# A change to a kernel

A Trainium2 kernel in raw Bass. Each change is traced through the code before it is run; then its result is given, and at the end why.

## The inputs

From the reference program:

~~~python
kernel_name = 'mk_perceiver_d4_seqx_r8_0d1e4b'
~~~

The reference program's inputs, by name, type and shape:

~~~text
x: float32 [16, 64, 256]
ctx_2048: float32 [16, 128, 256]
mask_BxS2_bf1: bool [16, 128]
mask_1xSxS2_ff0: float32 [1, 64, 128]
L0_xattn_Wq: float32 [256, 256]
L0_xattn_bq: float32 [256]
L0_xattn_Wkv: float32 [256, 512]
L0_xattn_bkv: float32 [512]
L0_xattn_Wp: float32 [256, 256]
L0_xattn_bp: float32 [256]
L0_attn_W_Q: float32 [16, 256, 128]
L0_attn_W_K: float32 [16, 256, 128]
L0_attn_W_V: float32 [16, 256, 128]
L0_attn_W_O: float32 [16, 128, 256]
L0_attn_b_Q: float32 [16, 128]
L0_attn_b_K: float32 [16, 128]
L0_attn_b_V: float32 [16, 128]
L0_attn_b_O: float32 [256]
L0_ffn_SU_ug: float32 [256]
L0_ffn_SU_dp: float32 [1024]
L0_ffn_Wscale_ug: float32 [2048]
L0_ffn_Wscale_dp: float32 [256]
L0_ffn_W_up: float32 [1024, 256]
L0_ffn_W_gate: float32 [1024, 256]
L0_ffn_W_down: float32 [256, 1024]
L1_xattn_Wq: float32 [256, 256]
L1_xattn_Wk: float32 [256, 64]
L1_xattn_Wv: float32 [256, 64]
L1_xattn_Wo: float32 [256, 256]
L1_attn_W_in: float32 [256, 1216]
L1_attn_W_out: float32 [512, 256]
L1_attn_dt_bias: float32 [64]
L1_attn_A_log: float32 [64]
L1_attn_D_param: float32 [64]
L1_attn_B_bias: float32 [64, 64]
L1_attn_C_bias: float32 [64, 64]
L1_attn_rope_freqs: float32 [64, 32]
L1_attn_norm_w: float32 [512]
L1_ffn_w_gate: float32 [1024, 256]
L1_ffn_w_up: float32 [1024, 256]
L1_ffn_w_down: float32 [256, 1024]
L2_xattn_Wq: float32 [256, 2048]
L2_xattn_bq: float32 [2048]
L2_xattn_Wk: float32 [256, 512]
L2_xattn_bk: float32 [512]
L2_xattn_Wv: float32 [256, 512]
L2_xattn_bv: float32 [512]
L2_xattn_Wo: float32 [2048, 256]
L2_xattn_qn_w: float32 [128]
L2_xattn_kn_w: float32 [128]
L2_attn_qkv_w: float32 [16, 48]
L2_attn_conv_w0: float32 [8, 1, 3, 3]
L2_attn_conv_b0: float32 [8]
L2_attn_conv_w1: float32 [8, 1, 3, 3]
L2_attn_conv_b1: float32 [8]
L2_attn_proj_w: float32 [16, 16]
L2_attn_proj_b: float32 [16]
L2_attn_ln_w: float32 [16]
L2_attn_ln_b: float32 [16]
L2_ffn_gate_w: float32 [8, 256]
L2_ffn_w1: float32 [8, 352, 256]
L2_ffn_w2: float32 [8, 256, 176]
L3_xattn_ln_w: float32 [256]
L3_xattn_ln_b: float32 [256]
L3_xattn_wq: float32 [2048, 256]
L3_xattn_wq_scale: float32 []
L3_xattn_q_in_scale: float32 [256]
L3_xattn_wqx: float32 [2048, 256]
L3_xattn_wqx_scale: float32 []
L3_xattn_qx_in_scale: float32 [256]
L3_xattn_wk: float32 [1024, 256]
L3_xattn_wk_scale: float32 []
L3_xattn_k_in_scale: float32 [256]
L3_xattn_wv: float32 [1024, 256]
L3_xattn_wv_scale: float32 []
L3_xattn_v_in_scale: float32 [256]
L3_xattn_w_kv_x: float32 [2048, 256]
L3_xattn_qln_w: float32 [128]
L3_xattn_qln_b: float32 [128]
L3_xattn_kln_w: float32 [128]
L3_xattn_kln_b: float32 [128]
L3_xattn_qxln_w: float32 [128]
L3_xattn_qxln_b: float32 [128]
L3_xattn_kxln_w: float32 [128]
L3_xattn_kxln_b: float32 [128]
L3_xattn_wproj: float32 [256, 4096]
L3_xattn_proj_w_scale: float32 []
L3_xattn_proj_in_scale: float32 []
L3_xattn_proj_smooth: float32 [4096]
L3_attn_Wq: float32 [2, 256, 256]
L3_attn_Wk: float32 [2, 256, 256]
L3_attn_Wv: float32 [2, 256, 256]
L3_attn_Wg: float32 [2, 256, 256]
L3_attn_Wo: float32 [2, 256, 256]
L3_attn_gn_gamma: float32 [2, 256]
L3_attn_gn_beta: float32 [2, 256]
L3_attn_W1: float32 [2, 256, 1024]
L3_attn_b1: float32 [2, 1024]
L3_attn_W2: float32 [2, 1024, 256]
L3_attn_b2: float32 [2, 256]
L3_attn_ln_gamma: float32 [256]
L3_attn_ln_beta: float32 [256]
L3_ffn_ln1_w: float32 [256]
L3_ffn_ln2_w: float32 [256]
L3_ffn_kv_d_w: float32 [256, 64]
L3_ffn_q_d_w: float32 [256, 64]
L3_ffn_k_u_w: float32 [64, 128]
L3_ffn_v_u_w: float32 [64, 256]
L3_ffn_q_u_w: float32 [64, 128]
L3_ffn_rope_k_w: float32 [256, 128]
L3_ffn_rope_q_w: float32 [64, 128]
L3_ffn_o_w: float32 [256, 256]
L3_ffn_sh_gate: float32 [256, 128]
L3_ffn_sh_up: float32 [256, 128]
L3_ffn_sh_down: float32 [128, 256]
L3_ffn_r_gate: float32 [7, 256, 128]
L3_ffn_r_up: float32 [7, 256, 128]
L3_ffn_r_down: float32 [7, 128, 256]
L3_ffn_router_w: float32 [256, 7]
L3_ffn_router_b: float32 [7]
~~~

## The kernel

This version passes the check below. Parts that the changes do not touch are left out, as marked.

~~~python
from contextlib import ExitStack
import numpy as np
import concourse.bass as bass
from concourse import mybir
F32 = mybir.dt.float32
BF16 = mybir.dt.bfloat16
ALU = mybir.AluOpType
ACT = mybir.ActivationFunctionType
AX_X = mybir.AxisListType.X
P = 128
B, S, D = 16, 64, 256
SC = 128
TILES = B * S // P
# ... lines 14 to 16 left out
    def __init__(self, sem, n=1, primed=False):
        self.sem, self.n, self.base = sem, n, n if primed else 0
    def value(self, t=0, k=None):
        return t * self.n + (self.base + (self.n if k is None else k))
class Order:
    def __init__(self, eng, sem, t=0):
        self.eng, self.sem, self.own, self.t, self.n, self.seen, self.last = eng, sem, t, t, 0, {}, sem
    def up(self, signal=None):
        if signal is None:
            self.n += 1
            self.last = self.sem
        else:
            self.seen[signal] = self.seen.get(signal, 0) + 1
            self.last = signal.sem
        return self.last
    def at(self, signal=None):
        return self.own * STEPS + self.n if signal is None else signal.value(self.t, self.seen[signal])
# ... lines 34 to 39 left out
    going, done = list(programs), object()
# ... lines 41 to 48 left out
def whole(program):
    for _ in program:
        pass
# ... lines 52 to 59 left out
class Layer:
    def __init__(self, nc, env, name):
        self.nc, self.env, self.name = nc, env, name
# ... lines 63 to 70 left out
        self.order = {e: self.sem(f"{e}_order") for e in ("pe", "dve", "act", "pool")}
# ... lines 72 to 77 left out
    def sb(self, name, shape, dt=F32):
        return self.ctx.enter_context(self.nc.sbuf_tensor(f"{self.name}{self.tag}_{name}", shape, dt))
    def banks(self, n):
        return [self.ctx.enter_context(self.nc.psum_tensor(f"{self.name}{self.tag}_bank{i}", [P, 512], F32)) for i in range(n)]
    def psum(self, name, shape, dt=F32):
        return self.ctx.enter_context(self.nc.psum_tensor(f"{self.name}{self.tag}_{name}", shape, dt))
# ... lines 84 to 88 left out
    def sig(self, name, n=1, primed=False):
        return Signal(self.sem(name), n, primed)
# ... lines 91 to 98 left out
def tile_of(x, t):
    return x[:, bass.ds(t, 1), :].rearrange("p a d -> p (a d)")
def flat(ap):
    return ap.rearrange("p a d -> p (a d)")
class Norm:
    def __init__(self, L, name, eps, centred=True, primed=False):
        self.L, self.eps = L, eps
# ... lines 106 to 112 left out
    def vector(self, o, x):
        v = self.L.nc.vector
        if self.sq is None:
            v.bn_stats(self.stats[:], x).then_inc(o.up(), 1)
            o.eng.wait_ge(o.sem, o.at())
            o.eng.sem_inc(o.up(), 1)
            v.bn_aggr(self.mv[:], self.stats[:]).then_inc(o.up(self.have_var), 1)
            o.eng.wait_ge(self.have_var.sem, o.at(self.have_var))
            yield
            o.eng.wait_ge(self.have_rstd.sem, self.have_rstd.value(o.t))
            v.tensor_scalar(self.y[:], x, self.mv[:, 0:1], self.rstd[:], ALU.subtract, ALU.mult).then_inc(o.up(self.normed), 1)
            o.eng.wait_ge(self.normed.sem, o.at(self.normed))
        else:
            v.tensor_tensor(self.sq[:], x, x, ALU.mult).then_inc(o.up(), 1)
            o.eng.wait_ge(o.sem, o.at())
            v.reduce_sum(self.mv[:, 0:1], self.sq[:], AX_X).then_inc(o.up(), 1)
            o.eng.wait_ge(o.sem, o.at())
            v.tensor_scalar(self.mv[:, 1:2], self.mv[:, 0:1], 1.0 / D, None, ALU.mult).then_inc(o.up(self.have_var), 1)
            o.eng.wait_ge(self.have_var.sem, o.at(self.have_var))
            yield
            o.eng.wait_ge(self.have_rstd.sem, self.have_rstd.value(o.t))
            v.tensor_scalar(self.y[:], x, self.rstd[:], None, ALU.mult).then_inc(o.up(self.normed), 1)
            o.eng.wait_ge(self.normed.sem, o.at(self.normed))
# ... lines 136 to 149 left out
    def scalar(self, o, bank, scale=None, bias=None):
# ... lines 151 to 164 left out
        ins = nc.tensor.matmul(out, wT(c), rhs(c), start=start and n == 0, stop=stop and n == chunks - 1)
# ... lines 166 to 168 left out
        ins = nc.tensor.matmul(out, wT(c), rhs(c), start=start and c == 0, stop=stop and c == chunks - 1)
# ... lines 170 to 186 left out
    def __init__(self, L, name, keys, hd, scale, banks, q, k, v, mask=None, o_bias=None, o_factor=None, meanwhile=None, e=None, pb=None, pt=None, oT=None):
        self.L, self.keys, self.hd, self.scale, self.banks = L, keys, hd, scale, banks
# ... lines 189 to 228 left out
        for half in range(2):
# ... lines 230 to 264 left out
        for half in range(2):
# ... lines 266 to 338 left out
class NormedHeads:
    def __init__(self, L, name, normed, plain, eps, centred, banks, scratch, scales=None):
        self.L, self.normed, self.plain, self.eps, self.centred, self.banks = L, normed, plain, eps, centred, banks
        self.n, self.scales = 4 * len(normed), scales
        sb = lambda x, *shape: L.sb(f"{name}_{x}", [P, self.n, *shape])
# ... lines 344 to 346 left out
        N = len(normed)
# ... lines 348 to 368 left out
        for u, (_, scale, dst) in enumerate(self.plain):
# ... lines 370 to 381 left out
        for u, (_, weight, bias, dst) in enumerate(self.normed):
# ... lines 383 to 398 left out
        first, second = self.stats[:, :, 1:3], self.stats[:, :, 4:6]
# ... lines 400 to 436 left out
    def __init__(self, L, name, experts, inner, xT, w_in, w_out, banks, y_bank, iota, fixed=0, factor=1.0):
        self.L, self.E, self.I, self.xT, self.w_in, self.w_out = L, experts, inner, xT, w_in, w_out
# ... lines 439 to 451 left out
        self.y_ps = L.sig(f"{name}_y_ps")
# ... lines 453 to 508 left out
    def vector(self, o):
        v, I = self.L.nc.vector, self.I
        for e in range(self.E + 2):
            yield
            if e >= self.E:
                continue
            o.eng.wait_ge(self.silu.sem, self.silu.value(o.t, e + 1))
            v.scalar_tensor_tensor(out=self.act[:, e % 2, :], in0=self.hb[e % 2][:, I:2 * I], scalar=self.cw[:, e:e + 1], in1=self.sg[:, e % 2, :],
                                     op0=ALU.mult, op1=ALU.mult).then_inc(o.up(self.act_ready), 1)
class HeadPhase:
    def __init__(self, L, name, banks, fills, rows, dst, weight, bias, eps, centred=True, scale=None):
        self.L, self.banks, self.fills, self.rows, self.dst = L, banks, fills, rows, dst
        self.weight, self.bias, self.eps, self.centred, self.scale = weight, bias, eps, centred, scale
        sb = lambda x, *shape: L.sb(f"{name}_{x}", [P, 8, *shape])
# ... lines 523 to 563 left out
        last = o.up(None if self.centred or self.scale is not None else self.have_rstd)
# ... lines 565 to 586 left out
    def __init__(self, L, name, banks, fills, dst, scale=None, primed=False):
        self.L, self.banks, self.fills, self.dst, self.scale = L, banks, fills, dst, scale
# ... lines 589 to 599 left out
    def __init__(self, L, name, keys, scale, s_bank, t_bank, q, k, v, e, pb, pt, oT, mask=None, o_bias=None, o_factor=None, primed=False):
        self.L, self.keys, self.scale, self.s_bank, self.t_bank = L, keys, scale, s_bank, t_bank
# ... lines 602 to 628 left out
    def mix(self, pe, t, half):
        pe.wait_ge(self.pT_ready.sem, self.pT_ready.value(t, half + 1))
        if half:
            pe.wait_ge(self.out_taken.sem, self.out_taken.value(t, half))
        for h in range(8):
            out = self.s_bank[h // 4][:, (h % 4) * P:(h % 4 + 1) * P]
            if self.keys == S:
                ins = self.L.nc.tensor.matmul(out, self.v(half * 8 + h, 0), self.pt[:, h, :], start=True, stop=True)
            else:
                for b in range(2):
                    ins = self.L.nc.tensor.matmul(out[:, b * S:(b + 1) * S], self.v(half * 8 + h, b), self.pt[:, h, b * S:(b + 1) * S], start=True, stop=True)
        ins.then_inc(self.out_ps.sem, 1)
# ... lines 641 to 643 left out
        self.L.nc.scalar.activation(e, e, ACT.Exp, scale=1.0 if self.mask is not None else self.scale).then_inc(o.up(self.exped), 1)
# ... lines 645 to 662 left out
    def weigh(self, o, g):
        v = self.L.nc.vector
        o.eng.wait_ge(self.exped.sem, self.exped.value(o.t, g + 1))
        e = self.e[:, g, :, :]
        v.reduce_sum(self.sum[:, g, :], e, AX_X).then_inc(o.up(), 1)
        o.eng.wait_ge(o.sem, o.at())
        v.reciprocal(self.inv[:, g, :], self.sum[:, g, :]).then_inc(o.up(), 1)
        o.eng.wait_ge(o.sem, o.at())
        inv = self.inv[:, g, :].unsqueeze(2).broadcast_to([P, self.gh, self.keys])
        if self.keys == S:
            for b in range(2):
                r = slice(b * S, (b + 1) * S)
                v.tensor_tensor(self.pb[r, :, r], e[r], inv[r], ALU.mult).then_inc(o.up(self.probs if b else None), 1)
        else:
            v.tensor_tensor(self.pb[:, g * 8:(g + 1) * 8, :], e, inv, ALU.mult).then_inc(o.up(self.probs), 1)
# ... lines 678 to 685 left out
def l0_xattn(nc, env):
    H, HD, SLOT = 16, 16, 64
    HP = H // 2
# ... lines 689 to 693 left out
    with Layer(nc, env, "l0x") as L:
# ... lines 695 to 717 left out
        norm = Norm(L, "ln", 1e-5)
# ... lines 719 to 732 left out
        out_ps, o_ready, oT_ps, oT_taken, y_ps, tile_done = (L.sig(n) for n in ("out_ps", "o_ready", "oT_ps", "oT_taken", "y_ps", "tile_done"))
# ... lines 734 to 741 left out
        def _(pe):
# ... lines 743 to 747 left out
            mm = nc.tensor.matmul
# ... lines 749 to 806 left out
            def mix(t, h, before):
                if h == 0 and before:
                    pe.wait_ge(o_ready.sem, o_ready.value(t - 1))
                for j in range(KT):
                    if j % (KT // 2) == 0:
                        pe.wait_ge(pT_taken.sem, pT_taken.value(t, 2 * h + 1 + j // (KT // 2)))
                    ins = mm(o_ps[:, h * HD:(h + 1) * HD], pt[:, h % 2, j * P:(j + 1) * P], vv[:, j, h * HD:(h + 1) * HD], start=j == 0, stop=j == KT - 1)
                if h == H - 1:
                    ins.then_inc(out_ps.sem, 1)
# ... lines 816 to 862 left out
            last = TILES - 1
# ... lines 864 to 988 left out
        def _(dve):
# ... lines 990 to 1089 left out
            def tile_steps(o, t, before):
# ... lines 1091 to 1094 left out
                for i in range(H):
# ... lines 1096 to 1108 left out
                    if i == H // 2 - 3:
                        o.t = t + 1
                        normalising = norm.vector(o, tile_of(env.x, t + 1))
# ... lines 1112 to 1136 left out
def l0_attn(nc, env):
    H = 16
    with Layer(nc, env, "l0a") as L:
# ... lines 1140 to 1143 left out
        bank = L.banks(8)
        def one_of_two(n, bank):
# ... lines 1146 to 1156 left out
            y_ps, tile_done = L.sig("y_ps"), L.sig("tile_done")
            def tensor_program(pe, t):
# ... lines 1159 to 1161 left out
                for u in range(12):
                    units.before_fill(pe, t, u)
                    i, kind = u // 3, u % 3
# ... lines 1165 to 1197 left out
            def vector_program(dve, t):
# ... lines 1199 to 1203 left out
                for u in range(12):
                    if kinds[u] == "qk":
                        dve.wait_ge(units.filled.sem, units.filled.value(t, u + 1))
                        dst, bias = (qT, bq) if u % 3 == 0 else (kT, bk)
# ... lines 1208 to 1250 left out
def l0_ffn(nc, env):
# ... lines 1252 to 1254 left out
    with Layer(nc, env, "l0f") as L:
# ... lines 1256 to 1263 left out
        bank = L.banks(8)
        wd_turned, wd_ready = L.sig("wd_turned", 4), L.sig("wd_ready")
        def one_of_two(n, bank):
# ... lines 1267 to 1274 left out
            y_ps, tile_done = L.sig("y_ps"), L.sig("tile_done")
# ... lines 1276 to 1389 left out
def l1_xattn(nc, env):
    H, HD, KV = 16, 16, 4
    NEG = -3.4028234663852886e38
    with Layer(nc, env, "l1x") as L:
# ... lines 1394 to 1398 left out
        bank = L.banks(8)
        def one_of_two(n, bank):
            L.tag = str(n)
            order = L.orders()
            bias = L.sb("bias", [P, H, SC])
# ... lines 1404 to 1413 left out
            y_ps, tile_done = L.sig("y_ps"), L.sig("tile_done")
            def tensor_program(pe, t):
# ... lines 1416 to 1433 left out
                project(nc, bank[2][:, 0:D], lambda c: att.oT[:, c, :], lambda c: wo[:, c, :], DC).then_inc(y_ps.sem, 1)
            def scalar_program(act, t):
# ... lines 1436 to 1439 left out
                nc.scalar.activation(flat(kT[:]), bank[1][:], ACT.Copy).then_inc(o.up(), 1)
                nc.scalar.activation(flat(vv[:]), bank[2][:, 0:P], ACT.Copy).then_inc(o.up(kv_ready), 1)
# ... lines 1442 to 1447 left out
            def gpsimd_program(pool, t):
                o = Order(pool, order["pool"], t)
                yield from norm.pool(o)
                nc.gpsimd.tensor_tensor(bias[:], alibi[:], neg[:, bass.ds(t * 2 + n, 1), :].broadcast_to([P, H, SC]), ALU.add).then_inc(o.up(bias_ready), 1)
# ... lines 1452 to 1454 left out
            def vector_program(dve, t):
                v = nc.vector
                o = Order(dve, order["dve"], t)
                xt = tile_of(env.x, t * 2 + n)
# ... lines 1459 to 1461 left out
                for c in range(DC):
                    v.tensor_tensor(qT[:, 8 * c:8 * c + 8, :], bank[0][:, c * P:(c + 1) * P].unsqueeze(1).broadcast_to([P, 8, P]),
                                      own[:].unsqueeze(2).broadcast_to([P, 8, P]), ALU.mult).then_inc(o.up(q_ready if c else None), 1)
# ... lines 1465 to 1467 left out
                dve.wait_ge(y_ps.sem, y_ps.value(t))
# ... lines 1469 to 1501 left out
        def _(dve):
# ... lines 1503 to 1505 left out
            v.tensor_scalar(flat(neg[:]), flat(key_mask[:]), -1.0, -NEG, ALU.add, ALU.mult).then_inc(s.up(neg_ready), 1)
# ... lines 1507 to 1509 left out
def l1_attn(nc, env):
    H, HP, N = 64, 8, 64
    NG = H // 4
    INNER = H * HP
    TWO_PI = 2.0 * float(np.pi)
    MAGIC = 1.5 * 2.0 ** 23
    with Layer(nc, env, "l1a") as L:
        w_in, w_out = L.sb("w_in", [P, DC, 2 * INNER + 3 * N]), L.sb("w_out", [P, INNER // P, D])
        dt_bias, a_log, d_param = L.sb("dt_bias", [P, H]), L.sb("a_log", [P, H]), L.sb("d_param", [P, H])
        bc_bias = L.sb("bc_bias", [P, 4, NG])
        freqs, norm_w = L.sb("freqs", [H, NG, P]), L.sb("norm_w", [P, INNER // P])
        tri, upto, after = L.sb("tri", [P, P]), L.sb("upto", [P, S]), L.sb("after", [P, P])
        zs, xh, u, dx = (L.sb(n, [P, INNER]) for n in ("silu_z", "xh", "u", "dx"))
        y0, ay, ex, dt, dta = (L.sb(n, [P, H]) for n in ("dt_raw", "dt_abs", "dt_exp", "dt", "dt_a"))
        sq, ss, rs = L.sb("bc_sq", [P, 2, N]), L.sb("bc_ss", [P, 2]), L.sb("bc_rstd", [P, 2])
        bcx = L.sb("bc_spread", [P, 4, 4, 32])
        vt = L.sb("vt", [P, 4, P])
        cum = L.sb("cum", [H, P])
        turn, frac, cs, sn = (L.sb(n, [P, NG * P]) for n in ("turn", "frac", "cos", "sin"))
        v1 = [L.sb(f"v1_{i}", [P, NG, P]) for i in range(2)]
        v2 = [L.sb(f"v2_{i}", [P, NG, P]) for i in range(2)]
        r1 = [L.sb(f"r1_{i}", [P, NG, P]) for i in range(2)]
# ... lines 1532 to 1537 stand in the diff
        sig = L.sig
# ... lines 1539 to 1569 stand in the diff
            for dst, name in ((w_in, "W_in"), (dt_bias, "dt_bias"), (a_log, "A_log"), (d_param, "D_param"), (bc_bias, "bc_bias"), (freqs, "freqs"),
                              (norm_w, "norm_w"), (tri, "tri"), (upto, "upto"), (after, "after"), (w_out, "W_out")):
                sp.dma_start(dst[:], d["L1_attn_" + name]).then_inc(L.dma_in, L.loaded())
        @block.tensor
# ... lines 1574 to 1582 stand in the diff
                pe.wait_ge(norm.ready.sem, norm.ready.value(t))
                for ps, lo, n in ((bank[2], 2 * INNER, 3 * N), (bank[0], 0, INNER), (bank[1], INNER, INNER)):
                    ins = project(nc, ps[:, 0:n], lambda c: norm.yT[:, c, :], lambda c: w_in[:, c, lo:lo + n], DC)
                ins.then_inc(proj_ps.sem, 1)
            def turn_states(t):
                pe.wait_ge(bc_spread.sem, bc_spread.value(t))
                for k in range(4):
                    ins = nc.tensor.transpose(bank[3][:, k * P:(k + 1) * P], bcx[:, k, :, :].rearrange("p r n -> p (r n)"), env.ident[:])
                ins.then_inc(vt_ps.sem, 1)
                pe.wait_ge(dt_ready.sem, dt_ready.value(t))
                mm(bank[2][0:H, 256:384], dt[:], tri[:], start=True, stop=True).then_inc(cum_ps.sem, 1)
            def angles(t):
                pe.wait_ge(cum_ready.sem, cum_ready.value(t))
                pe.wait_ge(vt_ready.sem, vt_ready.value(t))
                for i in range(4):
                    for j in range(4):
                        ins = mm(phi_banks[i][:, j * P:(j + 1) * P], freqs[:, 4 * i + j, :], cum[:], start=True, stop=True)
                    ins.then_inc(phi_ps.sem, 1)
            project_in(0)
            turn_states(0)
            angles(0)
            with pe.Fori(0, TILES) as t:
                pe.wait_ge(frac_ready.sem, frac_ready.value(t))
                for r in range(2):
# ... lines 1607 to 1658 stand in the diff
            s = nc.scalar
            s.activation(a_neg[:], a_log[:], ACT.Exp).then_inc(a_exp.sem, 1)
            def soft_plus(o):
# ... lines 1662 to 1666 left out
                s.activation(ex[:], ex[:], ACT.Ln, bias=1.0).then_inc(o.up(ln1p_ready), 1)
                o.eng.wait_ge(ln1p_ready.sem, o.at(ln1p_ready))
                s.activation(xh[:], bank[1][:], ACT.Copy).then_inc(o.up(x_taken), 1)
                o.eng.wait_ge(x_taken.sem, o.at(x_taken))
            def states_out(o):
                act.wait_ge(vt_ps.sem, vt_ps.value(o.t))
                s.activation(flat(vt[:]), bank[3][:], ACT.Copy).then_inc(o.up(vt_ready), 1)
                o.eng.wait_ge(vt_ready.sem, o.at(vt_ready))
# ... lines 1675 to 1680 stand in the diff
                o.eng.wait_ge(sin_ready.sem, o.at(sin_ready))
                s.activation(turn[:], frac[:], ACT.Abs).then_inc(o.up(), 1)
                o.eng.wait_ge(o.sem, o.at())
                s.activation(cs[:], turn[:], ACT.Sin, scale=-TWO_PI, bias=env.half_pi[:]).then_inc(o.up(cos_ready), 1)
                o.eng.wait_ge(cos_ready.sem, o.at(cos_ready))
            first = Order(act, L.sem("act_first_order"))
# ... lines 1687 to 1698 stand in the diff
                        h = 16 * r + 8 * j
                        s.activation(flat(decay[:, h:h + 8, :]), bank[4 + j][:], ACT.Exp).then_inc(o.up(exp_ready if j else None), 1)
                o.t = t + 1
# ... lines 1702 to 1712 stand in the diff
        def _(pool):
            pool.wait_ge(L.dma_in, 16 * L.loads)
            g_ = nc.gpsimd
            def norms(o):
                whole(norm.pool(o))
# ... lines 1718 to 1745 stand in the diff
                pool.wait_ge(g_var.sem, g_var.value(t))
                g_.tensor_tensor(grs[:], gss[:], env.neg_half[:], ALU.pow).then_inc(o.up(g_rstd), 1)
# ... lines 1748 to 1751 left out
        def _(dve):
            v = nc.vector
            dve.wait_ge(L.dma_in, 16 * L.loads)
# ... lines 1755 to 1760 stand in the diff
            def time_steps(o):
                dve.wait_ge(proj_ps.sem, proj_ps.value(o.t))
# ... lines 1763 to 1774 left out
                for k in range(2):
                    src = bank[2][:, k * N:(k + 1) * N].rearrange("p (e n) -> p e n", e=2).unsqueeze(2).broadcast_to([P, 2, 4, 32])
                    v.tensor_scalar(bcx[:, 2 * k:2 * k + 2, :, :], src, rs[:, k:k + 1], None, ALU.mult).then_inc(o.up(bc_spread if k else None), 1)
                dve.wait_ge(ln1p_ready.sem, ln1p_ready.value(o.t))
                v.scalar_tensor_tensor(out=dt[:], in0=y0[:], scalar=0.0, in1=ex[:], op0=ALU.max, op1=ALU.add).then_inc(o.up(), 1)
                o.eng.wait_ge(o.sem, o.at())
# ... lines 1781 to 1788 stand in the diff
                    v.tensor_scalar(turn[:, c], phi_banks[i][:], MAGIC, -MAGIC, ALU.add, ALU.add).then_inc(o.up(), 1)
                    o.eng.wait_ge(o.sem, o.at())
                    v.tensor_tensor(frac[:, c], phi_banks[i][:], turn[:, c], ALU.subtract).then_inc(o.up(frac_ready if i == 3 else None), 1)
            first = Order(dve, L.sem("dve_first_order"))
# ... lines 1793 to 1840 stand in the diff
                dve.wait_ge(z_taken.sem, z_taken.value(t))
                v.scalar_tensor_tensor(out=g[:], in0=bank[6][:], scalar=float(N) ** -0.5, in1=dx[:], op0=ALU.mult, op1=ALU.add).then_inc(o.up(), 1)
                dve.wait_ge(o.sem, o.at())
                v.tensor_tensor(g[:], g[:], zs[:], ALU.mult).then_inc(o.up(), 1)
# ... lines 1845 to 1850 left out
                dve.wait_ge(g_var.sem, o.at(g_var))
# ... lines 1852 to 1857 stand in the diff
                dve.wait_ge(o.sem, o.at())
                dve.sem_inc(o.sem, o.rest())
def l1_ffn(nc, env):
# ... lines 1861 to 1863 left out
    with Layer(nc, env, "l1f") as L:
# ... lines 1865 to 1870 left out
        def one_of_two(n):
# ... lines 1872 to 1877 left out
            g_ps, u_ps = L.psum("g_ps", [P, 512]), L.psum("u_ps", [P, 512])
# ... lines 1879 to 1883 left out
            y_ps, tile_done = L.sig("y_ps"), L.sig("tile_done")
            def quantise(o, x, width, scale, inv, q, done):
# ... lines 1886 to 1896 left out
                v.tensor_scalar(q[:], r[:, 0:width], -128.0, None, ALU.max).then_inc(o.up(done), 1)
                o.eng.wait_ge(o.last, o.at(done))
            def tensor_program(pe, t):
# ... lines 1900 to 1906 left out
                for j in range(2):
# ... lines 1908 to 1910 left out
                    for w, ps in (("gate", g_ps), ("up", u_ps)):
# ... lines 1912 to 1920 left out
                project(nc, y_bank[:, 0:D], lambda c: hqT[:, c * P:(c + 1) * P], lambda c: wq["down"][:, c * D:(c + 1) * D], FC).then_inc(y_ps.sem, 1)
            def scalar_program(act, t):
# ... lines 1923 to 1930 left out
                for j in range(2):
                    yield
                    act.wait_ge(hid_ps.sem, hid_ps.value(t, j + 1))
                    s.activation(gate[:, j * 512:(j + 1) * 512], g_ps[:], ACT.Silu, scale=sc_g[:]).then_inc(o.up(gate_ready), 1)
# ... lines 1935 to 1945 left out
            def vector_program(dve, t):
                v = nc.vector
                o = Order(dve, order["dve"], t)
                xt = tile_of(env.x, t * 2 + n)
# ... lines 1950 to 1980 left out
        def _(pe):
            mm = nc.tensor.matmul
            pe.wait_ge(sums.sem, sums.value())
            mm(tiles[0]["bank"][:, 0:4], ones[:], total[:], start=True, stop=True).then_inc(total_ps.sem, 1)
# ... lines 1985 to 2012 left out
            v.tensor_scalar(ws[:], tiles[0]["bank"][:, 0:4], 1.0 / (FF * D), 1e-5, ALU.mult, ALU.add).then_inc(s.up(), 1)
# ... lines 2014 to 2025 left out
def l2_xattn(nc, env):
    H, KV = 16, 4
    with Layer(nc, env, "l2x") as L:
        wq, wk, wv, wo = L.sb("wq", [P, DC, H * P]), L.sb("wk", [P, DC, KV * P]), L.sb("wv", [P, DC, KV * P]), L.sb("wo", [P, H, D])
        bv = L.sb("bv", [P, H])
        NB = H + KV
        bias, bias_rest = L.sb("bias", [3, NB * P]), L.sb("bias_rest", [3, NB * P])
# ... lines 2033 to 2040 left out
        bank = L.banks(8)
        s_bank, t_bank, pair = bank[0:2], bank[2:4], (bank[4:6], bank[6:8])
        y_bank, ln_bank = t_bank[0][:, 0:D], t_bank[1]
        norm = Norm(L, "ln", 1e-5)
# ... lines 2045 to 2068 left out
        y_ps, tile_done = L.sig("y_ps"), L.sig("tile_done", primed=True)
# ... lines 2070 to 2176 left out
        def _(dve):
# ... lines 2178 to 2184 left out
            hi, mid, lo = bias_part
# ... lines 2186 to 2201 left out
            with dve.Fori(0, TILES) as t:
# ... lines 2203 to 2205 left out
                normalising = norm.vector(o, tile_of(env.x, t + 1))
# ... lines 2207 to 2229 left out
def l2_attn(nc, env):
    N8, C, W = 8, 16, 16
    with Layer(nc, env, "l2a") as L:
# ... lines 2233 to 2248 left out
        bank = L.banks(8)
        norm = Norm(L, "ln", 1e-5, primed=True)
        x_stored, xs_loaded, res_stored, back_loaded = (L.sem(n) for n in ("x_stored", "xs_loaded", "res_stored", "back_loaded"))
        qkv_ps, qkv_ready = L.sig("qkv_ps"), L.sig("qkv_ready", primed=True)
        row_ready, attT_ps, attT_ready, proj_ps, pr_ready = (L.sig(n) for n in ("row_ready", "attT_ps", "attT_ready", "proj_ps", "pr_ready"))
# ... lines 2254 to 2285 left out
        def mix(eng, o, branch):
            x, out, p, t = view(qkv, branch, 2 * C), view(att_v, branch, 0), sc[branch], tmp[branch]
            for k in range(8):
                eng.tensor_tensor(t[k % 2][:], p[:, :, :, k].unsqueeze(3).broadcast_to(full), x[:, :, k, :].unsqueeze(2).broadcast_to(full), ALU.mult).then_inc(o.up(), 1)
                o.eng.wait_ge(o.sem, o.at())
                eng.tensor_tensor(out, out, t[k % 2][:], ALU.add).then_inc(o.up(), 1)
            o.eng.wait_ge(o.sem, o.at())
# ... lines 2293 to 2464 left out
        bank = L.banks(8)
# ... lines 2466 to 2551 left out
        self.L = L
# ... lines 2553 to 2555 left out
    def __call__(self, o, dst, src, done=None):
# ... lines 2557 to 2570 left out
def l3_xattn(nc, env):
    H, G = 16, 8
    with Layer(nc, env, "l3x") as L:
# ... lines 2574 to 2592 left out
        bank = L.banks(8)
        s_bank, t_bank, pair = bank[0:2], bank[2:4], (bank[4:6], bank[6:8])
        y_bank, ln_bank = t_bank[0][:, 0:D], t_bank[1]
        norm, ln = Norm(L, "n", 1e-5), Norm(L, "ln", 1e-5)
        ctx_loaded = L.sig("ctx_loaded", 16)
        xq_ready, cat_ready = L.sig("xq_ready"), L.sig("cat_ready", 4)
        own_y_ps, own_y_taken, y_ps, tile_done = L.sig("own_y_ps"), L.sig("own_y_taken"), L.sig("y_ps"), L.sig("tile_done", primed=True)
# ... lines 2600 to 2606 left out
        def heads(name, n, fills, dst, weight, scale=None):
            return HeadPhase(L, name, pair[n], fills, rows_[n], dst, hw(weight + "_w"), hw(weight + "_b"), 1e-5, scale=scale)
# ... lines 2609 to 2870 left out
    LAYERS_, H, HD, FF = 2, 8, 32, 1024
# ... lines 2872 to 2878 left out
        decay, own = L.sb("decay", [P, H, P]), L.sb("own", [P, 4])
        bank = L.banks(8)
# ... lines 2881 to 3079 left out
    H, NE, I = 16, 8, 128
# ... lines 3081 to 3084 left out
        cos, sin = L.sb("cos", [P, DC, P]), L.sb("sin", [P, DC, P])
# ... lines 3086 to 3089 left out
        bank = L.banks(8)
# ... lines 3091 to 3244 left out
        env = Env()
        env.dram = dram
        env.x = ctx.enter_context(nc.sbuf_tensor("x_stream", [P, TILES + 1, D], F32))
        env.ident = ctx.enter_context(nc.sbuf_tensor("ident", [P, P], F32))
        env.neg_half = ctx.enter_context(nc.sbuf_tensor("neg_half", [P, 1], F32))
        env.euler = ctx.enter_context(nc.sbuf_tensor("euler", [P, 1], F32))
        env.eps = {e: ctx.enter_context(nc.sbuf_tensor(f"eps_{n}", [P, 1], F32)) for n, e in enumerate((1e-5, 1e-6))}
        env.half_pi = ctx.enter_context(nc.sbuf_tensor("half_pi", [P, 1], F32))
        env.ones_row = ctx.enter_context(nc.sbuf_tensor("ones_row", [1, 512], F32))
# ... lines 3254 to 3332 left out
    s_ = np.arange(S)
    up = (s_[:, None] <= s_[None, :]).astype(np.float32)
# ... lines 3335 to 3370 left out
    both = lambda fn, a: np.ascontiguousarray(np.stack([fn(a[l]) for l in range(2)], 1))
# ... lines 3372 to 3385 left out
    def place(k_rows, at, w_lat, w_rope, rope_cols=range(8)):
# ... lines 3387 to 3400 left out
    up = np.concatenate([g("sh_up")[None], g("r_up")])
# ... lines 3402 to 3423 left out
~~~

## The check

Each version is built for the chip and then run in the instruction-level simulator with its race detector on. The run must end, and the outputs must be finite and agree with the reference within bounds. A version can fail by a data race, a semaphore race, a deadlock, NaN or inf, wrong values, a read of memory that it has not written, or a refusal by the build. The simulator fills memory that was never written with NaN and refuses most reads of bytes that still belong to an earlier tile.

## Change 1, to the kernel above

~~~diff
--- before.py
+++ after.py
@@ -1532,6 +1532,9 @@
         r2 = [L.sb(f"r2_{i}", [P, NG, P]) for i in range(2)]
         steps_, decay = L.sb("steps", [P, 16, S]), L.sb("decay", [P, H, S])
         gm = L.sb("gm", [P, H, S])
+        BIG = -2.0 ** 15
+        later, same = L.sb("later", [S, 2, S], BF16), L.sb("same", [S, 8, S], BF16)
+        later_f = L.sb("later_f", [S, S])
         g, gsq, gss, grs, gT = L.sb("g", [P, INNER]), L.sb("g_sq", [P, INNER]), L.sb("g_ss", [P, 1]), L.sb("g_rstd", [P, 1]), L.sb("gT", [P, INNER // P, P])
         bank = L.banks(8)
         norm = Norm(L, "ln", 1e-5)
@@ -1539,31 +1542,14 @@
         proj_ps, z_taken, x_taken, raw_ready, ln1p_ready, dt_ready = (sig(n) for n in ("proj_ps", "z_taken", "x_taken", "raw_ready", "ln1p_ready", "dt_ready"))
         bc_var, bc_rstd, bc_spread, vt_ps, vt_ready = (sig(n) for n in ("bc_var", "bc_rstd", "bc_spread_ready", "vt_ps", "vt_ready"))
         cum_ps, cum_ready, phi_ps, frac_ready, sin_ready, cos_ready = sig("cum_ps"), sig("cum_ready"), sig("phi_ps", 4), sig("frac_ready"), sig("sin_ready"), sig("cos_ready")
-        b_ready, c_ready, steps_ready, diff_ps, exp_ready, decay_ready = sig("b_ready"), sig("c_ready"), sig("steps_ready", 2), sig("diff_ps", 4), sig("exp_ready", 4), sig("decay_ready", 4)
-        late_steps_ready, c_started, c_second = sig("late_steps_ready", 2), sig("c_started"), sig("c_second_ready")
+        roped, c_biased, steps_ready, diff_ps, exp_ready = sig("roped", 2), sig("c_biased"), sig("steps_ready", 4), sig("diff_ps", 4), sig("exp_ready", 4)
+        masks_set = sig("masks_set")
         g_ps, gm_ready, y_ps, g_var, g_rstd, g_ready = sig("g_ps", 2), sig("gm_ready", 2), sig("y_ps"), sig("g_var"), sig("g_rstd_ready"), sig("g_ready")
         gT_ps, gT_ready, out_ps, tile_done, u_ready = sig("gT_ps"), sig("gT_ready"), sig("out_ps"), sig("tile_done"), sig("u_ready")
         a_neg, a_exp = L.sb("a_neg", [P, H]), L.sig("a_exp")
         phi_banks = (bank[3], bank[4], bank[5], bank[2])
         f = lambda m: m[:].rearrange("p g t -> p (g t)")
         block = L.block()
-        def rotate(eng, o, kind, done):
-            a, b, x, y = v1[kind], v2[kind], r1[kind], r2[kind]
-            eng.tensor_tensor(f(x), f(a), cs[:], ALU.mult).then_inc(o.up(), 1)
-            eng.tensor_tensor(f(y), f(a), sn[:], ALU.mult).then_inc(o.up(), 1)
-            o.eng.wait_ge(o.sem, o.at())
-            eng.tensor_tensor(f(a), f(b), sn[:], ALU.mult).then_inc(o.up(), 1)
-            eng.tensor_tensor(f(b), f(b), cs[:], ALU.mult).then_inc(o.up(), 1)
-            o.eng.wait_ge(o.sem, o.at())
-            eng.tensor_tensor(f(x), f(x), f(a), ALU.subtract).then_inc(o.up(), 1)
-            eng.tensor_tensor(f(y), f(y), f(b), ALU.add).then_inc(o.up(), 1)
-            o.eng.wait_ge(o.sem, o.at())
-            o.eng.sem_inc(done.sem, 1)
-        def biased(eng, o, kind):
-            for e, dst in enumerate((v1[kind], v2[kind])):
-                eng.tensor_tensor(dst[:], vt[:, 2 * kind + e, :].unsqueeze(1).broadcast_to([P, NG, P]),
-                                    bc_bias[:, 2 * kind + e, :].unsqueeze(2).broadcast_to([P, NG, P]), ALU.add).then_inc(o.up(), 1)
-            o.eng.wait_ge(o.sem, o.at())
         @block.sync
         def _(sp):
             d = env.dram
@@ -1574,9 +1560,27 @@
         def _(pe):
             pe.wait_ge(L.dma_in, 16 * L.loads)
             mm = nc.tensor.matmul
+            pe.wait_ge(masks_set.sem, masks_set.value())
             def differences():
                 for j in range(2):
-                    ins = mm(bank[4 + j][:], after[:], flat(steps_[:, 8 * j:8 * j + 8, :]), start=True, stop=True)
+                    mm(bank[4 + j][:], later[:].rearrange("p b s -> p (b s)"), same[:].rearrange("p h s -> p (h s)"), start=True, stop=False)
+                    ins = mm(bank[4 + j][:], after[:], flat(steps_[:, 8 * j:8 * j + 8, :]), start=False, stop=True)
+                ins.then_inc(diff_ps.sem, 1)
+            def group_scores(half):
+                for j in range(8):
+                    for hh in range(4):
+                        for b in range(2):
+                            out = bank[hh][b * S:(b + 1) * S, j * S:(j + 1) * S]
+                            r = slice(hh * 32, (hh + 1) * 32)
+                            tok = slice(b * S, (b + 1) * S)
+                            mm(out, r1[0][r, 8 * half + j, tok], r1[1][r, 8 * half + j, tok], start=True, stop=False)
+                            ins = mm(out, r2[0][r, 8 * half + j, tok], r2[1][r, 8 * half + j, tok], start=False, stop=True)
+                ins.then_inc(g_ps.sem, 1)
+            def mix(lo, hi):
+                for h in range(lo, hi):
+                    for b in range(2):
+                        r = slice(b * S, (b + 1) * S)
+                        ins = mm(bank[6][r, h * HP:(h + 1) * HP], gm[r, h, :], u[r, h * HP:(h + 1) * HP], start=True, stop=True)
                 return ins
             def project_in(t):
                 whole(norm.tensor(pe, t, bank[7]))
@@ -1607,52 +1611,38 @@
                     pe.wait_ge(steps_ready.sem, steps_ready.value(t, r + 1))
                     if r:
                         pe.wait_ge(exp_ready.sem, exp_ready.value(t, r))
-                    differences().then_inc(diff_ps.sem, 1)
-                pe.wait_ge(b_ready.sem, b_ready.value(t))
-                pe.wait_ge(c_ready.sem, c_ready.value(t))
-                pe.wait_ge(c_second.sem, c_second.value(t))
+                    differences()
                 pe.wait_ge(z_taken.sem, z_taken.value(t))
                 pe.wait_ge(x_taken.sem, x_taken.value(t))
-                for half in range(2):
-                    if half:
-                        pe.wait_ge(late_steps_ready.sem, late_steps_ready.value(t, 2))
-                        pe.wait_ge(exp_ready.sem, exp_ready.value(t, 3))
-                        differences().then_inc(diff_ps.sem, 1)
-                        pe.wait_ge(gm_ready.sem, gm_ready.value(t, 1))
-                    for j in range(8):
-                        if half == 0 and j == 4:
-                            pe.wait_ge(late_steps_ready.sem, late_steps_ready.value(t, 1))
-                            pe.wait_ge(exp_ready.sem, exp_ready.value(t, 2))
-                            differences().then_inc(diff_ps.sem, 1)
-                        for hh in range(4):
-                            for b in range(2):
-                                out = bank[hh][b * S:(b + 1) * S, j * S:(j + 1) * S]
-                                r = slice(hh * 32, (hh + 1) * 32)
-                                tok = slice(b * S, (b + 1) * S)
-                                mm(out, r1[0][r, 8 * half + j, tok], r1[1][r, 8 * half + j, tok], start=True, stop=False)
-                                ins = mm(out, r2[0][r, 8 * half + j, tok], r2[1][r, 8 * half + j, tok], start=False, stop=True)
-                    ins.then_inc(g_ps.sem, 1)
+                pe.wait_ge(roped.sem, roped.value(t, 1))
+                group_scores(0)
+                for r in range(2, 4):
+                    pe.wait_ge(steps_ready.sem, steps_ready.value(t, r + 1))
+                    pe.wait_ge(exp_ready.sem, exp_ready.value(t, r))
+                    differences()
+                pe.wait_ge(gm_ready.sem, gm_ready.value(t, 1))
+                pe.wait_ge(roped.sem, roped.value(t, 2))
+                group_scores(1)
                 pe.wait_ge(u_ready.sem, u_ready.value(t))
+                pe.sem_inc(L.order["pe"], 1)
+                mix(0, H // 2)
                 pe.wait_ge(gm_ready.sem, gm_ready.value(t, 2))
                 project_in(t + 1)
                 pe.sem_inc(L.order["pe"], 1)
-                for h in range(H):
-                    if h == H // 4:
-                        turn_states(t + 1)
-                    if h == H // 2:
-                        angles(t + 1)
-                    if h in (H // 4, H // 2):
-                        pe.sem_inc(L.order["pe"], 1)
-                    for b in range(2):
-                        r = slice(b * S, (b + 1) * S)
-                        ins = mm(bank[6][r, h * HP:(h + 1) * HP], gm[r, h, :], u[r, h * HP:(h + 1) * HP], start=True, stop=True)
-                ins.then_inc(y_ps.sem, 1)
+                mix(H // 2, 3 * H // 4)
+                turn_states(t + 1)
+                pe.sem_inc(L.order["pe"], 1)
+                mix(3 * H // 4, H).then_inc(y_ps.sem, 1)
+                angles(t + 1)
                 pe.wait_ge(g_ready.sem, g_ready.value(t))
                 for c in range(INNER // P):
                     ins = nc.tensor.transpose(bank[7][:, c * P:(c + 1) * P], g[:, c * P:(c + 1) * P], env.ident[:])
                 ins.then_inc(gT_ps.sem, 1)
                 pe.wait_ge(gT_ready.sem, gT_ready.value(t))
                 project(nc, bank[7][:, 0:D], lambda c: gT[:, c, :], lambda c: w_out[:, c, :], INNER // P).then_inc(out_ps.sem, 1)
+            pe.wait_ge(frac_ready.sem, frac_ready.value(TILES))
+            pe.wait_ge(steps_ready.sem, steps_ready.value(TILES, 1))
+            differences()
         @block.scalar
         def _(act):
             act.wait_ge(L.dma_in, 16 * L.loads)
@@ -1675,6 +1665,11 @@
                 act.wait_ge(cum_ps.sem, cum_ps.value(o.t))
                 s.activation(cum[:], bank[2][0:H, 256:384], ACT.Copy, scale=1.0 / TWO_PI).then_inc(o.up(cum_ready), 1)
                 o.eng.wait_ge(cum_ready.sem, o.at(cum_ready))
+            def biased_c(o):
+                for e, dst in enumerate((v1[1], v2[1])):
+                    for k in range(NG):
+                        last = e and k == NG - 1
+                        s.activation(dst[:, k, :], vt[:, 2 + e, :], ACT.Identity, bias=bc_bias[:, 2 + e, k:k + 1]).then_inc(o.up(c_biased if last else None), 1)
             def sines(o):
                 act.wait_ge(frac_ready.sem, frac_ready.value(o.t))
                 s.activation(sn[:], frac[:], ACT.Sin, scale=TWO_PI).then_inc(o.up(sin_ready), 1)
@@ -1687,12 +1682,13 @@
             whole(norm.scalar(first, bank[7]))
             soft_plus(first)
             states_out(first)
+            biased_c(first)
             sines(first)
+            act.wait_ge(proj_ps.sem, proj_ps.value(0))
+            s.activation(zs[:], bank[0][:], ACT.Silu).then_inc(first.up(z_taken), 1)
+            act.wait_ge(z_taken.sem, first.at(z_taken))
             with act.Fori(0, TILES) as t:
                 o = Order(act, L.order["act"], t)
-                act.wait_ge(proj_ps.sem, proj_ps.value(t))
-                s.activation(zs[:], bank[0][:], ACT.Silu).then_inc(o.up(z_taken), 1)
-                act.wait_ge(z_taken.sem, o.at(z_taken))
                 for r in range(4):
                     act.wait_ge(diff_ps.sem, diff_ps.value(t, r + 1))
                     for j in range(2):
@@ -1702,11 +1698,17 @@
                 whole(norm.scalar(o, bank[7]))
                 soft_plus(o)
                 states_out(o)
+                act.wait_ge(roped.sem, roped.value(t))
+                biased_c(o)
                 sines(o)
                 o.t = t
                 act.wait_ge(gT_ps.sem, gT_ps.value(t))
                 for c in range(INNER // P):
                     s.activation(gT[:, c, :], bank[7][:, c * P:(c + 1) * P], ACT.Copy, scale=norm_w[:, c:c + 1]).then_inc(o.up(gT_ready if c == 3 else None), 1)
+                o.t = t + 1
+                s.activation(zs[:], bank[0][:], ACT.Silu).then_inc(o.up(z_taken), 1)
+                act.wait_ge(z_taken.sem, o.at(z_taken))
+                o.t = t
                 act.wait_ge(o.sem, o.at())
                 act.sem_inc(o.sem, o.rest())
         @block.gpsimd
@@ -1718,28 +1720,10 @@
                 pool.wait_ge(bc_var.sem, bc_var.value(o.t))
                 g_.tensor_tensor(rs[:], ss[:], env.neg_half[:].broadcast_to([P, 2]), ALU.pow).then_inc(o.up(bc_rstd), 1)
                 o.eng.wait_ge(bc_rstd.sem, o.at(bc_rstd))
-                pool.wait_ge(vt_ready.sem, vt_ready.value(o.t))
-                biased(g_, o, 1)
             first = Order(pool, L.sem("pool_first_order"))
             norms(first)
             with pool.Fori(0, TILES) as t:
                 o = Order(pool, L.order["pool"], t)
-                pool.wait_ge(dt_ready.sem, dt_ready.value(t))
-                for r in range(2):
-                    if r:
-                        pool.wait_ge(diff_ps.sem, diff_ps.value(t, r))
-                    g_.tensor_tensor(steps_[:], dta[:, 16 * r:16 * r + 16].unsqueeze(2).broadcast_to([P, 16, S]), upto[:].unsqueeze(1).broadcast_to([P, 16, S]), ALU.mult).then_inc(o.up(steps_ready), 1)
-                    pool.wait_ge(steps_ready.sem, o.at(steps_ready))
-                pool.wait_ge(cos_ready.sem, cos_ready.value(t))
-                pool.wait_ge(sin_ready.sem, sin_ready.value(t))
-                a, b, x, y = (f(m[1]) for m in (v1, v2, r1, r2))
-                g_.tensor_tensor(x, a, cs[:], ALU.mult).then_inc(o.up(), 1)
-                g_.tensor_tensor(y, a, sn[:], ALU.mult).then_inc(o.up(), 1)
-                pool.wait_ge(o.sem, o.at())
-                g_.tensor_tensor(a, b, sn[:], ALU.mult).then_inc(o.up(c_started), 1)
-                pool.wait_ge(c_started.sem, o.at(c_started))
-                g_.tensor_tensor(x, x, a, ALU.subtract).then_inc(o.up(c_ready), 1)
-                pool.wait_ge(c_ready.sem, o.at(c_ready))
                 o.t = t + 1
                 norms(o)
                 o.t = t
@@ -1755,6 +1739,12 @@
             s_ = Order(dve, L.sem("setup_order"))
             dve.wait_ge(a_exp.sem, a_exp.value())
             v.tensor_scalar(a_neg[:], a_neg[:], -1.0, None, ALU.mult).then_inc(s_.up(), 1)
+            v.tensor_tensor(later_f[:], upto[0:S, :], env.ident[0:S, 0:S], ALU.subtract).then_inc(s_.up(), 1)
+            dve.wait_ge(s_.sem, s_.at())
+            for b in range(2):
+                v.tensor_scalar(later[:, b, :], later_f[:], BIG, None, ALU.mult).then_inc(s_.up(), 1)
+            v.tensor_copy(same[:], env.ident[0:S, 0:S].unsqueeze(1).broadcast_to([S, 8, S])).then_inc(s_.up(masks_set), 1)
+            dve.wait_ge(masks_set.sem, masks_set.value())
             dve.wait_ge(s_.sem, s_.at())
             heads = lambda a: a[:].rearrange("p (h e) -> p h e", e=HP)
             per_head = lambda a: a[:].unsqueeze(2).broadcast_to([P, H, HP])
@@ -1781,8 +1771,6 @@
                 v.tensor_tensor(dta[:], dt[:], a_neg[:], ALU.mult).then_inc(o.up(dt_ready), 1)
                 o.eng.wait_ge(dt_ready.sem, o.at(dt_ready))
             def fractions(o):
-                dve.wait_ge(vt_ready.sem, vt_ready.value(o.t))
-                biased(v, o, 0)
                 for i in range(4):
                     dve.wait_ge(phi_ps.sem, phi_ps.value(o.t, i + 1))
                     c = slice(i * 512, (i + 1) * 512)
@@ -1793,48 +1781,75 @@
             whole(norm.vector(first, tile_of(env.x, 0)))
             time_steps(first)
             fractions(first)
+            def biased_b(o):
+                dve.wait_ge(vt_ready.sem, vt_ready.value(o.t))
+                for e, dst in enumerate((v1[0], v2[0])):
+                    v.tensor_tensor(dst[:], vt[:, e, :].unsqueeze(1).broadcast_to([P, NG, P]),
+                                    bc_bias[:, e, :].unsqueeze(2).broadcast_to([P, NG, P]), ALU.add).then_inc(o.up(), 1)
+                o.eng.wait_ge(o.sem, o.at())
+            def steps_of(o, r):
+                if r:
+                    dve.wait_ge(diff_ps.sem, diff_ps.value(o.t, r))
+                v.tensor_tensor(steps_[:], dta[:, 16 * r:16 * r + 16].unsqueeze(2).broadcast_to([P, 16, S]), upto[:].unsqueeze(1).broadcast_to([P, 16, S]), ALU.mult).then_inc(o.up(steps_ready), 1)
+            def rope(o, half, stage):
+                c = slice(half * NG * P // 2, (half + 1) * NG * P // 2)
+                cos, sin = cs[:, c], sn[:, c]
+                both = [tuple(f(m[kind])[:, c] for m in (v1, v2, r1, r2)) for kind in range(2)]
+                if stage == 0:
+                    for a, b, x, y in both:
+                        v.tensor_tensor(x, a, cos, ALU.mult).then_inc(o.up(), 1)
+                        v.tensor_tensor(y, a, sin, ALU.mult).then_inc(o.up(), 1)
+                    dve.wait_ge(o.sem, o.at())
+                if stage == 1:
+                    for a, b, x, y in both:
+                        v.tensor_tensor(a, b, sin, ALU.mult).then_inc(o.up(), 1)
+                        v.tensor_tensor(b, b, cos, ALU.mult).then_inc(o.up(), 1)
+                    dve.wait_ge(o.sem, o.at())
+                if stage == 2:
+                    for kind, (a, b, x, y) in enumerate(both):
+                        v.tensor_tensor(x, x, a, ALU.subtract).then_inc(o.up(), 1)
+                        v.tensor_tensor(y, y, b, ALU.add).then_inc(o.up(roped if kind else None), 1)
+                    dve.wait_ge(o.sem, o.at())
+            def begin(o):
+                dve.wait_ge(x_taken.sem, x_taken.value(o.t))
+                steps_of(o, 0)
+                v.tensor_tensor(heads(u), heads(xh), per_head(dt), ALU.mult).then_inc(o.up(u_ready), 1)
+                v.tensor_tensor(heads(dx), heads(xh), per_head(d_param), ALU.mult).then_inc(o.up(), 1)
+                dve.wait_ge(c_biased.sem, c_biased.value(o.t))
+                dve.wait_ge(cos_ready.sem, cos_ready.value(o.t))
+                dve.wait_ge(sin_ready.sem, sin_ready.value(o.t))
+                rope(o, 0, 0)
+                steps_of(o, 1)
+                rope(o, 0, 1)
+                rope(o, 0, 2)
+            def weigh(o, half):
+                dve.wait_ge(g_ps.sem, g_ps.value(o.t, half + 1))
+                dve.wait_ge(exp_ready.sem, exp_ready.value(o.t, 2 * half + 2))
+                for hh in range(4):
+                    sel = lambda a: a[:].rearrange("p (k q) t -> p k q t", q=4)[:, 8 * half:8 * half + 8, hh, :]
+                    v.tensor_tensor(sel(gm), bank[hh][:].rearrange("p (k t) -> p k t", t=S), sel(decay), ALU.mult).then_inc(o.up(gm_ready if hh == 3 else None), 1)
+            biased_b(first)
+            begin(first)
             with dve.Fori(0, TILES) as t:
                 o = Order(dve, L.order["dve"], t)
                 xt = tile_of(env.x, t)
-                dve.wait_ge(x_taken.sem, x_taken.value(t))
-                v.tensor_tensor(heads(u), heads(xh), per_head(dt), ALU.mult).then_inc(o.up(u_ready), 1)
-                dve.wait_ge(u_ready.sem, o.at(u_ready))
-                v.tensor_tensor(heads(dx), heads(xh), per_head(d_param), ALU.mult).then_inc(o.up(), 1)
-                dve.wait_ge(cos_ready.sem, cos_ready.value(t))
-                dve.wait_ge(sin_ready.sem, sin_ready.value(t))
-                rotate(v, o, 0, b_ready)
-                dve.wait_ge(c_started.sem, c_started.value(t))
-                b, y = f(v2[1]), f(r2[1])
-                v.tensor_tensor(b, b, cs[:], ALU.mult).then_inc(o.up(), 1)
-                dve.wait_ge(o.sem, o.at())
-                v.tensor_tensor(y, y, b, ALU.add).then_inc(o.up(c_second), 1)
-                dve.wait_ge(c_second.sem, o.at(c_second))
-                def steps_of(r):
-                    dve.wait_ge(diff_ps.sem, diff_ps.value(t, r))
-                    v.tensor_tensor(steps_[:], dta[:, 16 * r:16 * r + 16].unsqueeze(2).broadcast_to([P, 16, S]), upto[:].unsqueeze(1).broadcast_to([P, 16, S]), ALU.mult).then_inc(o.up(late_steps_ready), 1)
-                    dve.wait_ge(late_steps_ready.sem, o.at(late_steps_ready))
-                def causal_decay(r):
-                    dve.wait_ge(exp_ready.sem, exp_ready.value(t, r + 1))
-                    h = decay[:, 16 * r:16 * r + 16, :]
-                    v.tensor_tensor(h, h, upto[:].unsqueeze(1).broadcast_to([P, 16, S]), ALU.mult).then_inc(o.up(decay_ready), 1)
-                    dve.wait_ge(decay_ready.sem, o.at(decay_ready))
-                steps_of(2)
-                causal_decay(0)
-                causal_decay(1)
-                steps_of(3)
-                causal_decay(2)
-                for half in range(2):
-                    if half:
-                        causal_decay(3)
-                        o.t = t + 1
-                        whole(norm.vector(o, tile_of(env.x, t + 1)))
-                        o.t = t
-                    dve.wait_ge(g_ps.sem, g_ps.value(t, half + 1))
-                    for hh in range(4):
-                        sel = lambda a: a[:].rearrange("p (k q) t -> p k q t", q=4)[:, 8 * half:8 * half + 8, hh, :]
-                        v.tensor_tensor(sel(gm), bank[hh][:].rearrange("p (k t) -> p k t", t=S), sel(decay), ALU.mult).then_inc(o.up(gm_ready if hh == 3 else None), 1)
+                steps_of(o, 2)
+                rope(o, 1, 0)
+                weigh(o, 0)
+                rope(o, 1, 1)
+                steps_of(o, 3)
+                rope(o, 1, 2)
+                o.t = t + 1
+                normalising = norm.vector(o, tile_of(env.x, t + 1))
+                next(normalising)
+                o.t = t
+                weigh(o, 1)
+                o.t = t + 1
+                whole(normalising)
+                o.t = t
                 o.t = t + 1
                 time_steps(o)
+                biased_b(o)
                 fractions(o)
                 o.t = t
                 dve.wait_ge(y_ps.sem, y_ps.value(t))
@@ -1852,6 +1867,9 @@
                 dve.wait_ge(g_rstd.sem, g_rstd.value(t))
                 v.tensor_scalar(g[:], g[:], grs[:], None, ALU.mult).then_inc(o.up(g_ready), 1)
                 dve.wait_ge(g_ready.sem, o.at(g_ready))
+                o.t = t + 1
+                begin(o)
+                o.t = t
                 dve.wait_ge(out_ps.sem, out_ps.value(t))
                 v.tensor_tensor(xt, xt, bank[7][:, 0:D], ALU.add).then_inc(o.up(tile_done), 1)
                 dve.wait_ge(tile_done.sem, o.at(tile_done))
~~~

### Trace

1. Hunks in order.
   - SBUF: `BIG`, `later`, `same` (bf16) and `later_f` are new, 256 + 1024 + 256 bytes a partition.
   - Signals: `b_ready`, `c_ready`, `decay_ready`, `late_steps_ready`, `c_started` and `c_second` go. `roped` (2), `c_biased` and `masks_set` come, and `steps_ready` becomes 4.
   - PE: it waits for the masks. `differences` gets a mask matmul and its own increment, the loop is reordered, `mix` is split, `angles` follows `y_ps`, and one `differences()` follows the loop.
   - ACT: `biased_c` is new, and the Silu moves to the end of the previous tile.
   - Pool: steps, rotation and bias leave.
   - DVE: masks, all `steps_`, both rotations, `begin(t+1)` before `out_ps`, a split norm, no `causal_decay`.

2. Space. The visible tiles of this layer are near 183 KB, and `x_stream` with the shared tiles adds about 12 KB. With 1.5 KB more the sum is near 196 KB, against about 208 KiB usable. There are three fewer semaphores.

3. Mask values. `later[k,b,s]` is BIG·(upto − ident)[k,s] and `same[k,h,t]` is ident[k,t]. The product at row (b,s), column (h,t) is BIG·(upto − ident)[t,s], which is −32768 for t < s and 0 otherwise. The removed code multiplied by upto[s,t], so the same entries go to zero through exp(−32768). −32768 is exact in bf16, and the finite mask gives no NaN.

4. Mask operands. lhsT is [64,128], rhs is [64,512], both bf16 at partition 0, and the output is one full fp32 bank. The first matmul has `start=True` over all 128 partitions and 512 columns, and the second has `start=False`. By the Trainium skill's PSUM page the second accumulates where the first set the bits, and no other group opens in that bank between them.

5. Mask set-up order. The count is `a_neg` 1, `later_f` 2, wait at 2, two `later` writes 4, then `masks_set`. PE waits `masks_set.value()` = 1 before the loop; the DVE queue is FIFO, so `later` precedes `same`.

6. `steps_` on DVE. `steps_of(o, r)` waits `diff_ps.value(o.t, r)` only `if r`. Can step 0 of tile t+1 overwrite what `differences` 3 of tile t reads? `weigh(o, 1)` waits `exp_ready.value(o.t, 4)`, which ACT raises after `diff_ps` (t,4); `begin` comes later. Closed. The same wait protects `dta` before `time_steps(t+1)`.

7. Counts of `steps_ready`. `begin(first)` gives 1 and 2. Trip 0 gives 3 and 4, then 5 and 6 for tile 1. PE waits 1, 2, 3, 4, then 5. Trip 7 raises 31 and 32 and then 33. DVE then waits `diff_ps.value(8,1)` = 33 for its second step. The loop alone gives 32 increments, and the added tail after `frac_ready.value(TILES)` and `steps_ready.value(TILES, 1)` gives the 33rd. No hang on the last trip.

8. Does a middle trip hang, since DVE in trip t waits for PE of trip t+1? PE needs `g_ready(t)`, raised before `begin`; `gT_ready(t)` from ACT; then `frac_ready(t+1)` and `steps_ready` 4(t+1)+1, both already raised. ACT reaches gT after `sines(t+1)`, whose `frac_ready(t+1)` precedes the `y_ps` wait on DVE. PE's `out_ps(t)` is issued before its next trip. The loops are opened per engine (`pe.Fori`, `dve.Fori`). No cycle.

9. Inside a trip: PE differences 0 and 1, `roped` 2t+1, scores 0; DVE `weigh(0)`, then step 3 on `diff_ps(t,3)`. PE's third needs `steps_ready(t,3)`, which DVE raises before `weigh(0)`; its fourth needs step 3, which DVE issues after that third. PE then waits `gm_ready(t,1)` and `roped` 2t+2, both earlier on DVE than `weigh(1)`. The split norm only needs Pool's `norms`, whose remaining waits are `have_var(t+1)`, `bc_var(t+1)` and `g_var(t)`, in DVE's own order.

10. Rotation. Half slices of 1024 columns are 8 groups, matching `8 * half + j`. Stages 0, 1 and 2 each end with a wait on `o.sem`; stage 2's final `roped` write to `r2[1]` is not in that wait, but its reader is PE, which waits `roped`. The next DVE write to that half comes a tile later, after `g_ps` of the scores that read it. Old `r1`/`r2` half 0 is released by `g_ps(t,1)` in `weigh(0)`, half 1 by `g_ps(t,2)`.

11. `v1[1]`, `v2[1]` now come from ACT. Before overwriting, `act.wait_ge(roped.sem, roped.value(t))` is 2t+2, both halves. Readers wait `c_biased.value(o.t)`, on the last of 32 ordered ACTIVATEs. The bias operand `bc_bias[:, 2 + e, k:k + 1]` is [128,1], and Identity is a function that the ScalarE page names. `sines(t+1)` follows the same `roped` wait, so `cs` and `sn` are free.

12. `v1[0]`, `v2[0]` are written and read on DVE with waits. `vt` is rewritten for t+1 only after PE's `bc_spread(t+1)` wait, later on DVE than `biased_b(t)`. The wait removed from `fractions` is replaced by `biased_b`'s own `vt_ready` wait, and `phi_ps` itself follows `vt_ready`.

13. Silu moved. Its `proj_ps` wait is gone for t+1. Does anything order bank 0? ACT waits `gT_ps(t)`, which PE raises after `project_in(t+1)` in program order, and matmuls complete in order. `zs` is free because `gT_ps(t)` follows `g_ready(t)`, after the product with `zs`. `z_taken` is 1 from `first`, then t+2 per trip, matching PE's `z_taken.value(t)` before scores overwrite bank 0.

14. PSUM. Early `mix(0, H // 2)` covers heads 0–31, which `weigh(0)` wrote under `gm_ready(t,1)`. Bank 6 of the previous tile was read before `g_ready(t-1)`, which PE waited. Banks 4 and 5: `frac_ready(t)` for r=0, `exp_ready` after; `angles(t+1)` follows `gm_ready(t,2)`, after `exp_ready(t,4)`. Bank 3 for `turn_states` has the same wait. Bank 7's final DVE read precedes the next `normed`, which gates the next write.

15. `u`, `gm` and `dx`: `begin(t+1)` and the next `weigh` follow `y_ps(t)`; `dx` was consumed earlier on DVE with a wait. `decay(t+1)` needs `diff_ps(t+1,1)`, after `steps_ready(t+1,1)`, after `weigh(1)`. `xh(t+1)` is written after DVE's `begin(t)`: `soft_plus` lines are partly left out, but `ex` depends on `y0` from `time_steps(t+1)`.

16. Order counts. ACT gains 31 `up()` a trip, to about 41, and DVE is near 50. `STEPS` and `rest()` are left out, so the bound cannot be checked. PE still adds 3 per trip to its order semaphore.

17. Weighing. No printed line shows a race, cycle or wrong value. The riskiest access is `begin(t+1)` rewriting `steps_` without a direct wait, closed by `exp_ready.value(o.t, 2 * half + 2)` in `weigh`; the extra `differences()` closes the last trip. The unseen `STEPS` leaves some doubt. The forecast is a pass.

Verdict before the run: it passes the check (chance of passing: 83 in 100).

### Result

The version passed the check.

## Why change 1 passed

A near version deadlocked:

~~~text
DeadlockException: Deadlock detected!
simulate(): machine quiescent with 10 timeline(s) still parked — deadlock:
  The program has branches, so an instruction said to be still to come may never run.
  Core 0: DVE is stuck at I-5942 (TensorTensor, kernel.py:1790): l1a_diff_ps (Sem187) is 32 and must be >= 33. Everything found on this core that adds to it has run; PE I-5144 (Matmult, kernel.py:1567) is the last in program order.
[cut]
~~~

From that version to this one:

~~~diff
--- before.py
+++ after.py
@@ -1641,4 +1641,7 @@
                 pe.wait_ge(gT_ready.sem, gT_ready.value(t))
                 project(nc, bank[7][:, 0:D], lambda c: gT[:, c, :], lambda c: w_out[:, c, :], INNER // P).then_inc(out_ps.sem, 1)
+            pe.wait_ge(frac_ready.sem, frac_ready.value(TILES))
+            pe.wait_ge(steps_ready.sem, steps_ready.value(TILES, 1))
+            differences()
         @block.scalar
         def _(act):
~~~

The place most likely to break is the last trip. `begin(o)` with `o.t = t + 1` runs ahead of the `out_ps` wait, so in trip 7 it prepares a tile 8 for which no PE trip issues `differences()`.

Its `steps_of(o, 1)` waits `diff_ps.value(8, 1)` = 8·4 + 1 = 33, while eight trips of four `differences()` raise only 32. In this version PE issues one more after its loop: it waits `frac_ready.value(TILES)` = 9, then `steps_ready.value(TILES, 1)` = 33, and the final `differences()` raises `diff_ps` to 33. Both waits can be met: `fractions` raises `frac_ready` once before the loop and eight times inside it, and `begin` raises `steps_ready` to 33 before it waits for `diff_ps`.

The near version lacks exactly those three lines. Its message has DVE parked on `l1a_diff_ps` at 32, needing 33, with everything found that adds to it already run; the named PE Matmult is the last of these in program order.

The deciding rule comes from the code and the message: a wait must be matched by enough increments. The two added waits also put the extra `differences()` after the DVE reads of banks 4 and 5 and after the `steps_` write; leaving out either wait alone is not run.

On a chip. No chip run of this version is shown, and a pass in the simulator leaves that open.

The trace in hindsight. The forecast was right. Step 7 decided it: it ran trip 7, found 32 increments against a wait for 33, and matched the tail to the gap; the near version's message shows the same two numbers. Step 8 closed the cross-trip cycle. Step 16 rested on the left-out `STEPS` and `rest()`, and step 15 partly on left-out `soft_plus` lines; the pass settles the order-count doubt for the simulator's run.

To carry over. When a loop body starts preparing the next trip, count on the last trip each semaphore wait that this look-ahead makes, and check that the engine whose loop has ended still supplies those increments.
